# A change to a kernel

A Trainium2 kernel in raw Bass. Each change is traced through the code before it is run; then its result is given, and at the end why.

## The inputs

From the reference program:

~~~python
kernel_name = 'mk_prb_d1_jaxref_r8_d59b60'
_drawn_inputs = setup_inputs
def setup_inputs(seed: int=0):
    np.random.seed(seed)
    _w = jnp.asarray
    def _L0_attn_setup():
        import jax, jax.numpy as jnp
        import numpy as np
        N_HEADS = 16
        ROPE_BASE = 10000.0
        def _rope_tables(seq_len, d_head, dtype):
            inv_freq = 1.0 / ROPE_BASE ** (jnp.arange(0, d_head, 2, dtype=jnp.float32) / d_head)
            t = jnp.arange(seq_len, dtype=jnp.float32)
            freqs = t[:, None] * inv_freq[None, :]
            return (jnp.cos(freqs).astype(dtype), jnp.sin(freqs).astype(dtype))
        def _apply_rope(x, cos, sin):
            half = x.shape[-1] // 2
            x1, x2 = (x[..., :half], x[..., half:])
            return jnp.concatenate([x1 * cos - x2 * sin, x2 * cos + x1 * sin], axis=-1)
        key = jax.random.key(seed)
        k1, k2, k3 = jax.random.split(key, 3)
        d_model = 128
        x = jax.random.normal(k1, (2, 256, d_model), dtype=jnp.float32)
        w_qkv = jax.random.normal(k2, (d_model, 3 * d_model), dtype=jnp.float32) * d_model ** (-0.5)
        w_out = jax.random.normal(k3, (d_model, d_model), dtype=jnp.float32) * d_model ** (-0.5)
        return {'x': x, 'w_qkv': w_qkv, 'w_out': w_out}
    _L0_attn_in = _L0_attn_setup()
    def _L0_ffn_setup():
        import jax, jax.numpy as jnp
        import numpy as np
        D_MODEL = 128
        D_FF = 512
        NUM_EXPERTS = 8
        B, N = (16, 128)
        key = jax.random.key(seed)
        ks = jax.random.split(key, 7)
        s_in = 1.0 / np.sqrt(D_MODEL)
        s_ff = 1.0 / np.sqrt(D_FF)
        return {'x': jax.random.normal(ks[0], (B, N, D_MODEL), dtype=jnp.float32), 'Wr': jax.random.uniform(ks[1], (D_MODEL, NUM_EXPERTS), jnp.float32, -s_in, s_in), 'br': jax.random.uniform(ks[2], (NUM_EXPERTS,), jnp.float32, -s_in, s_in), 'W1': jax.random.uniform(ks[3], (NUM_EXPERTS, D_MODEL, D_FF), jnp.float32, -s_in, s_in), 'b1': jax.random.uniform(ks[4], (NUM_EXPERTS, D_FF), jnp.float32, -s_in, s_in), 'W2': jax.random.uniform(ks[5], (NUM_EXPERTS, D_FF, D_MODEL), jnp.float32, -s_ff, s_ff), 'b2': jax.random.uniform(ks[6], (NUM_EXPERTS, D_MODEL), jnp.float32, -s_ff, s_ff)}
    _L0_ffn_in = _L0_ffn_setup()
    _d = {'L0_attn_x': _L0_attn_in['x'], 'L0_attn_w_qkv': _L0_attn_in['w_qkv'], 'L0_attn_w_out': _L0_attn_in['w_out'], 'L0_ffn_Wr': _L0_ffn_in['Wr'], 'L0_ffn_br': _L0_ffn_in['br'], 'L0_ffn_W1': _L0_ffn_in['W1'], 'L0_ffn_b1': _L0_ffn_in['b1'], 'L0_ffn_W2': _L0_ffn_in['W2'], 'L0_ffn_b2': _L0_ffn_in['b2']}
    _x0 = _d['L0_attn_x']
    _d['L0_attn_x'] = jax.random.normal(jax.random.fold_in(jax.random.key(seed), 1), (16, 512, 128), dtype=_x0.dtype)
    del _x0
    return _d
def setup_inputs(seed=0):
    import zlib
    import numpy as np
    out = dict(_drawn_inputs(seed))
    spreads = {}
    factors = {'L0_ffn_b1': 3.023}
    for name, (base, spread) in spreads.items():
        noise = np.random.default_rng([zlib.crc32(name.encode()), seed]).standard_normal(out[name].shape)
        drawn = base * np.exp(spread * noise) if base else spread * noise
        out[name] = jnp.asarray(drawn.astype(out[name].dtype))
    for name, factor in factors.items():
        out[name] = (out[name] * factor).astype(out[name].dtype)
    return out
~~~

## The kernel

This version passes the check below. Parts that the changes do not touch are left out, as marked.

~~~python
import concourse.bass as bass
from concourse import mybir
from contextlib import ExitStack
def layernorm_attention_moe_kernel(
    nc: bass.Bass,
    x: bass.AP,
    w_qkv: bass.AP,
    w_out: bass.AP,
    Wr: bass.AP,
    br: bass.AP,
    W1: bass.AP,
    b1: bass.AP,
# ... lines 13 to 24 left out
):
# ... lines 26 to 32 left out
    B, S, D = x.shape
    E, _, F = W1.shape
    H = 16
    DH = D // H
    SCALE = float(DH) ** -0.5
    EPS = 1e-5
    TT = S // 128
    FC = F // 128
    KB = 64
    NBLK = S // KB
    PH = 4
    SLOTS = 18
    BANK = 512
# ... lines 46 to 58 left out
    GROUP_OPS = [1, 2, 2, 2, 1]
    N_MASK = 2 * 2 * sum(GROUP_OPS)
    def masked_after(half, group):
        return half * N_MASK // 2 + 2 * sum(GROUP_OPS[:group + 1])
# ... lines 63 to 70 stand in the diff
    N_PV = 2 * len(PV_PARTS)
    def row(b, off):
        return 2 * b[0] + (b[1] + off) if isinstance(b, tuple) else b + off
    def at(n_per_row, b, off, j):
        if isinstance(b, tuple):
            return b[0] * (2 * n_per_row) + ((b[1] + off) * n_per_row + j + 1)
# ... lines 77 to 84 stand in the diff
        return dram[half, 0:3 * DH, :].rearrange("(c d) (s n) -> d s c n", c=3, n=S)\
            .rearrange("d s c n -> (d s) c n")
    x_v = x.rearrange("b (t p) d -> b p t d", p=128)
    out_v = out.rearrange("b (t p) d -> b p t d", p=128)
    ctx = ExitStack()
    with ctx:
        def sb(name, shape, dt):
            return ctx.enter_context(nc.sbuf_tensor(name, shape, dt))
        def sem(name):
            return ctx.enter_context(nc.semaphore(name))
# ... lines 95 to 98 left out
        x_in = sb("x_in", [128, TT, D], fp32)
        x_res = sb("x_res", [128, TT, D], fp32)
        out_sb = sb("out_sb", [128, TT, D], fp32)
        xnT = [sb(f"xnT{i}", [128, S], fp32) for i in range(2)]
        x_sum = sb("x_sum", [128, 1], fp32)
        x_mean = sb("x_mean", [128, 1], fp32)
# ... lines 105 to 115 left out
        m_parts = sb("m_parts", [64, 2, 3, KB], bf16)
        pv_sb = sb("pv_sb", [128, 2, S], fp32)
        numer = sb("numer", [128, S], fp32)
# ... lines 119 to 124 stand in the diff
        w2_sb = [sb(f"w2_sb{i}", [128, FC, D], fp32) for i in range(2)]
        b1_sb = [sb(f"b1_sb{i}", [128, FC], fp32) for i in range(2)]
        b2_sb = [sb(f"b2_sb{i}", [128, D], fp32) for i in range(2)]
        wqkv_sb = sb("wqkv_sb", [128, 3 * D], fp32)
        w_rope_hi = sb("w_rope_hi", [128, 4, D], fp32r)
        w_rope_lo = sb("w_rope_lo", [128, 4, D], fp32r)
        xnT_hi = [sb(f"xnT_hi{i}", [128, S], fp32r) for i in range(2)]
        xnT_lo = [sb(f"xnT_lo{i}", [128, S], fp32r) for i in range(2)]
        w_out_sb = sb("w_out_sb", [128, D], fp32)
        wr_sb = sb("wr_sb", [128, E], fp32)
# ... lines 135 to 137 left out
        route_idx = sb("route_idx", [1, 8], u32)
        ident = sb("ident", [128, 128], fp32)
# ... lines 140 to 142 left out
        scores_ps = [ctx.enter_context(nc.psum_tensor(f"scores_ps{i}", [128, 2 * BANK], fp32)) for i in range(2)]
        max_ps = ctx.enter_context(nc.psum_tensor("max_ps", [128, 2 * BANK], fp32))
        pv_ps = ctx.enter_context(nc.psum_tensor("pv_ps", [128, BANK], fp32))
        misc_ps = ctx.enter_context(nc.psum_tensor("misc_ps", [128, BANK], fp32))
        table_loaded = sem("table_loaded")
        ident_loaded = sem("ident_loaded")
        const_loaded = sem("const_loaded")
# ... lines 150 to 154 left out
        res_loaded = sem("res_loaded")
# ... lines 156 to 159 left out
        xn_done = sem("xn_done")
        xnT_ps_done = sem("xnT_ps_done")
        xnT_done = sem("xnT_done")
        hi_done = sem("hi_done")
        lo_done = sem("lo_done")
        w1_hi_done = sem("w1_hi_done")
        w1_lo_done = sem("w1_lo_done")
        mean_done = sem("mean_done")
        route_ps_done = sem("route_ps_done")
        route_done = sem("route_done")
        top_done = sem("top_done")
        expert_done = sem("expert_done")
        expert_loaded = sem("expert_loaded")
        proj_done = sem("proj_done")
        rope_done = sem("rope_done")
# ... lines 175 to 178 left out
        part2_done = sem("part2_done")
# ... lines 180 to 185 left out
        m_split = sem("m_split")
# ... lines 187 to 191 left out
        v_done = sem("v_done")
        pv_done = sem("pv_done")
        pv_copied = sem("pv_copied")
        pv_written = sem("pv_written")
# ... lines 196 to 199 left out
        residual_done = sem("residual_done")
        out_done = sem("out_done")
        ffn1_done = sem("ffn1_done")
        relu_done = sem("relu_done")
        ffn2_done = sem("ffn2_done")
# ... lines 205 to 211 stand in the diff
                step(b, b % 2, lambda off, b=b: 0 <= b + off < B)
            with eng.Fori(0, (B - 4) // 2) as i:
                step((i, 1), 1, lambda off: True)
                step((i, 2), 0, lambda off: True)
            for b in range(B - 3, B + 1):
                step(b, b % 2, lambda off, b=b: 0 <= b + off < B)
        @block.sync
        def _(sp):
            sp.dma_start(x_in[:, :, :], x_v[0, :, :, :]).then_inc(x_loaded, 16)
            sp.dma_start(ident[:, :], ident_dram).then_inc(ident_loaded, 16)
            sp.dma_start(wqkv_sb[:, :], w_qkv).then_inc(const_loaded, 16)
            sp.dma_start(wr_sb[:, :], Wr).then_inc(const_loaded, 16)
            sp.dma_start(br_sb[:, :], br.rearrange("(a e) -> a e", a=1)).then_inc(const_loaded, 16)
            sp.dma_start(cosT[:, :], cos_dram).then_inc(const_loaded, 16)
# ... lines 226 to 236 left out
            def write_parts(b, qk):
                split = value(sp, at(2, b, 2, qk))
# ... lines 239 to 245 left out
            def load_stack(b, off, half, par, last_use):
                free, written = value(sp, last_use), value(sp, at(32, b, off, 31))
                if later(free):
                    sp.wait_ge(scores_done, free)
                sp.wait_ge(parts_written[half], written)
                cols = slice(half * HALF_COLS, (half + 1) * HALF_COLS)
                for g in range(2):
                    q, k = (dram[half, 0:3 * DH, g * HALF_COLS:(g + 1) * HALF_COLS].rearrange("(c d) n -> d c n", c=3)
                            for dram in (q_parts_dram, k_parts_dram))
                    for q_part, row, n in RUNS:
                        to = slice(ROW_GROUP * g + row, ROW_GROUP * g + row + n * DH)
                        sp.dma_start(k_stack[par][to, cols], k[:, 0:n, :]).then_inc(stack_loaded[half], 16)
                        sp.dma_start(q_stack[par][to, cols],
                                     q[:, q_part:q_part + 1, :].to_broadcast([DH, n, HALF_COLS]))\
                          .then_inc(stack_loaded[half], 16)
            def load_m_rows(b, off, half, par):
                sp.wait_ge(m_split, at(8, b, off, 4 * half + 3))
                for part in range(3):
                    for r in range(2):
                        col = half * HALF_COLS + 2 * S * r
                        sp.dma_start(q_stack[par][M_ROW + part:128:ROW_GROUP, col:col + 2 * S]
                                     .rearrange("g (a q) -> g a q", q=KB), m_parts[32 * r:32 * r + 32, half, part, :])\
                          .then_inc(m_rows_loaded[half], 16)
            def write_pv(half):
                sp.dma_start(pv_dram[128 * half:128 * half + 128, :], pv_sb[:, half, :]).then_inc(pv_written, 16)
            def gather(b, off):
                sp.wait_ge(pv_written, at(32, b, off, 31))
# ... lines 273 to 315 stand in the diff
                        sp.wait_ge(attn_done, first)
                    sp.wait_ge(pv_copied, second)
                    write_pv(0)
# ... lines 319 to 328 stand in the diff
        def _(pool):
            pool.memset(minus_half[:, :], -0.5).then_inc(half_ready, 1)
            pool.wait_ge(half_ready, 1)
            def fill_pads():
                pads = [(0, 8, 0.0), (64, 0, 0.0), (0, 16, 1.0), (64, 16, 0.0), (0, 24, 0.0), (64, 24, 1.0)]
                pool.wait_ge(rstd_done, 1)
                for n in range(12):
                    first, col, fill = pads[n % 6]
                    if later(v := n):
                        pool.wait_ge(pad_ready, v)
                    pool.memset(v_pad[n // 6][first:first + 64, :, :, col:col + 8], fill).then_inc(pad_ready, 1)
                pool.wait_ge(pad_ready, 12)
# ... lines 341 to 347 left out
            def mask_group(b, half, group):
# ... lines 349 to 362 left out
                pool.wait_ge(const_loaded, CONSTS)
                pool.wait_ge(masked, both)
            def rotate(b, qk):
                pool.wait_ge(rope_done, at(4, b, 2, 2 * qk + 1))
                pool.tensor_tensor(rope_a[:, qk, :], rope_a[:, qk, :], rope_b[:, qk, :], ALU.add)\
                    .then_inc(rotated, 1)
            def rest(b, qk):
                pool.wait_ge(part0_done, at(2, b, 2, qk))
                pool.tensor_tensor(rope_b[:, qk, :], rope_a[:, qk, :], parts[:, qk, 0, :], ALU.subtract)\
                    .then_inc(rest_done, 1)
            def last_part(b, qk):
                pool.wait_ge(part1_done, at(2, b, 2, qk))
                pool.tensor_tensor(parts[:, qk, 2, :], rope_b[:, qk, :], parts[:, qk, 1, :], ALU.subtract)\
# ... lines 376 to 416 stand in the diff
            act.wait_ge(half_ready, 1)
            nc.scalar.activation(x_sum[:, :], minus_half[:, 0:1], ACT.Exp).then_inc(table_loaded, 1)
            act.wait_ge(table_loaded, 1)
            def exp(b, k):
                act.wait_ge(scores_done, at(SLOTS, b, 0, k))
                last = k % 9 // 2
                if later(v := at(N_PV, b, 0, last) if k >= 9 else at(N_PV, b, -1, 5 + last)):
                    act.wait_ge(pv_done, v)
                nc.scalar.activation(probs[:, k % 9, :], scores_ps[k % 2][:, :], ACT.Exp, scale=SCALE)\
# ... lines 426 to 431 stand in the diff
                nc.scalar.activation(hT[:, c, :], misc_ps[:, :], ACT.Relu, bias=b1_sb[1 - par][:, c:c + 1])\
                  .then_inc(relu_done, 1)
            def part(b, qk, i):
                src = rope_a if i == 0 else rope_b
                act.wait_ge(rotated if i == 0 else rest_done, at(2, b, 2, qk))
                if i == 0 and qk == 0:
                    for half in range(2):
                        if later(v := at(32, b, 1, 31)):
                            act.wait_ge(parts_written[half], v)
                nc.scalar.activation(parts[:, qk, i, :], src[:, qk, :], ACT.Copy)\
                  .then_inc(part0_done if i == 0 else part1_done, 1)
            def step(b, par, has):
# ... lines 444 to 463 stand in the diff
                        for r in range(2):
                            nc.scalar.activation(
# ... lines 466 to 483 stand in the diff
            pe.wait_ge(ident_loaded, 16)
            def slot_cols(half, r, pp):
                return half * HALF_COLS + (2 * r + pp) * S
            def scores(b, par, k):
                half, chunk = k // 9, k % 9
                freed, loaded = value(pe, at(SLOTS, b, 0, k - 2)), value(pe, at(M_LOADS, b, 0, M_LOADS - 1))
                pe.wait_ge(ident_loaded, 16)
                if chunk == 0:
                    pe.wait_ge(m_rows_loaded[half], loaded)
# ... lines 493 to 496 left out
                for pp, j, col in pieces(chunk):
                    for g in range(2):
                        heads = slice(ROW_GROUP * g, ROW_GROUP * g + ROWS)
                        for r in range(2):
                            c = slot_cols(half, r, pp)
                            last = nc.tensor.matmul(
# ... lines 503 to 506 left out
            def max_scores(b, par, k):
                half, chunk = k // 9, k % 9
                freed, loaded = value(pe, at(SLOTS, b, 1, k - 1)), value(pe, at(LOADS, b, 1, LOADS - 1))
# ... lines 510 to 539 left out
            def pv(b, off, par, half, i):
# ... lines 541 to 545 left out
                for j in PV_PARTS[i]:
                    for p in range(PH):
                        ch, col = PLACE[p % 2, j]
                        col += BANK * (p // 2)
                        last = nc.tensor.matmul(pv_ps[32 * p:32 * p + 32, KB * j:S],
# ... lines 551 to 553 left out
                last.then_inc(pv_done, 1)
            def transpose_max(b, off, half):
                pe.wait_ge(row_max_done, at(16, b, off, 8 * half + 7))
                for r in range(2):
                    last = nc.tensor.matmul(misc_ps[32 * r:32 * r + 32, 0:KB],
                                            row_max[:, half, :, :].rearrange("q p i -> q (p i)"),
                                            ident[:, KB * r:KB * r + KB], start=True, stop=True)
                last.then_inc(maxT_done, 1)
            def split_product(ps, w_hi, w_lo, par):
# ... lines 563 to 608 stand in the diff
                                misc_ps[64 * r:64 * r + 64, KB * j:KB * j + KB],
                                xnT[1 - par][:, KB * j:KB * j + KB],
# ... lines 611 to 633 stand in the diff
                        pe.wait_ge(out_done, at(1, b, -2, 0))
                    pe.wait_ge(attn_done, at(1, b, -1, 0))
                    for t in range(TT):
# ... lines 637 to 654 stand in the diff
                        scores(b, par, k)
                    if has(1):
                        max_scores(b, par, k)
                    if k in PV_SLOT and has(PV_SLOT[k][0]):
                        off, half, i = PV_SLOT[k]
# ... lines 660 to 663 left out
        def _(dve):
            def order_weights():
                w_rope = hT[:, :, 0:D]
                dve.wait_ge(const_loaded, CONSTS)
                for qk in range(2):
                    for half in range(2):
                        src = wqkv_sb[:, qk * D + 64 * half:qk * D + 64 * half + 64]\
                            .rearrange("k (h d) -> k d h", d=DH)
                        plain, swapped = (w_rope[:, 2 * qk + i, 64 * half:64 * half + 64]
                                          .rearrange("k (d h) -> k d h", d=DH) for i in range(2))
                        nc.vector.tensor_copy(plain, src).then_inc(w_ready, 1)
                        nc.vector.tensor_copy(swapped[:, 0:4, :], src[:, 4:8, :]).then_inc(w_ready, 1)
                        nc.vector.tensor_copy(swapped[:, 4:8, :], src[:, 0:4, :]).then_inc(w_ready, 1)
                dve.wait_ge(w_ready, 12)
                nc.vector.tensor_copy(w_rope_hi[:, :, :], w_rope).then_inc(w_ready, 1)
                dve.wait_ge(w_ready, 13)
                nc.vector.tensor_tensor(w_rope_lo[:, :, :], w_rope, w_rope_hi[:, :, :], ALU.subtract)\
                  .then_inc(w_ready, 1)
# ... lines 682 to 696 left out
            def split_max(b, off, half):
# ... lines 698 to 700 left out
                dve.wait_ge(maxT_done, at(2, b, off, half))
                nc.vector.tensor_scalar(m_parts[:, half, 0, :], mT, -1.0, None, ALU.mult).then_inc(m_split, 1)
                dve.wait_ge(m_split, at(8, b, off, 4 * half))
                nc.vector.scalar_tensor_tensor(out=m_rest[:, :], in0=mT, scalar=-1.0, in1=m_parts[:, half, 0, :],
                                               op0=ALU.mult, op1=ALU.subtract).then_inc(m_split, 1)
                dve.wait_ge(m_split, at(8, b, off, 4 * half + 1))
                nc.vector.tensor_copy(m_parts[:, half, 1, :], m_rest[:, :]).then_inc(m_split, 1)
# ... lines 708 to 719 stand in the diff
                k, k_rest = rope_a[:, 1, :], rope_b[:, 1, :]
                dve.wait_ge(rope_done, 4)
                dve.wait_ge(rotated, 1)
                nc.vector.tensor_tensor(k, k, k_rest, ALU.add).then_inc(rotated, 1)
                dve.wait_ge(part0_done, 2)
                dve.wait_ge(rest_done, 1)
                nc.vector.tensor_tensor(k_rest, k, parts[:, 1, 0, :], ALU.subtract).then_inc(rest_done, 1)
                dve.wait_ge(part1_done, 2)
                dve.wait_ge(part2_done, 1)
# ... lines 729 to 742 stand in the diff
                    dve.wait_ge(expert_loaded, v)
                nc.vector.max_index(route_idx[:, :], route_max[:, :], route[:, :]).then_inc(expert_done, 1)
            def reciprocals(b, quarter):
# ... lines 746 to 749 left out
            def normalise(b):
                dve.wait_ge(recip_done, at(4, b, -1, 3))
                nc.vector.tensor_tensor(numer[:, :], numer[:, :], denom[:, :], ALU.mult).then_inc(attn_done, 1)
            def ln_stats(b):
                dve.wait_ge(x_loaded, at(16, b, 3, 15))
                for t in range(TT):
                    nc.vector.bn_stats(stats[:, t, :], x_in[:, t, :]).then_inc(stats_done, 1)
                for t in range(TT):
                    done = value(dve, at(TT, b, 3, t))
                    dve.wait_ge(x_loaded, 16)
                    dve.wait_ge(stats_done, done)
                    nc.vector.bn_aggr(mean_var[:, t, :], stats[:, t, :]).then_inc(aggr_done, 1)
                dve.wait_ge(aggr_done, at(TT, b, 3, TT - 1))
                nc.vector.tensor_scalar(var_eps[:, :], mean_var[:, :, 1], EPS, None, ALU.add).then_inc(var_done, 1)
            def ln_apply(b):
                dve.wait_ge(rstd_done, at(1, b, 3, 0))
                for t in range(TT):
                    nc.vector.tensor_scalar(x_in[:, t, :], x_in[:, t, :], mean_var[:, t, 0:1], rstd[:, t:t + 1],
                                            ALU.subtract, ALU.mult).then_inc(xn_done, 1)
            def step(b, par, has):
# ... lines 770 to 817 stand in the diff
_OUTS = [((16, 512, 128), 'float32')]
def _constants():
    import numpy as np
    from concourse import mybir
    bf16 = mybir.dt.np(mybir.dt.bfloat16)
    S, DH, KB, MASKED = 512, 8, 64, -1e30
    ident = np.eye(128, dtype=np.float32)
# ... lines 825 to 858 left out
~~~

## The check

Each version is built for the chip and then run in the instruction-level simulator with its race detector on. The run must end, and the outputs must be finite and agree with the reference within bounds. A version can fail by a data race, a semaphore race, a deadlock, NaN or inf, wrong values, a read of memory that it has not written, or a refusal by the build. The simulator fills memory that was never written with NaN and refuses most reads of bytes that still belong to an earlier tile.

## Change 1, to the kernel above

~~~diff
--- before.py
+++ after.py
@@ -63,8 +63,9 @@
     PV_PARTS = [[0], [1, 7], [2, 6], [3, 5], [4]]
     PV_SLOT = {5: (0, 0, 0), 6: (0, 0, 1), 8: (0, 0, 2), 10: (0, 0, 3), 12: (0, 0, 4),
                14: (0, 1, 0), 15: (0, 1, 1), 17: (0, 1, 2), 1: (-1, 1, 3), 3: (-1, 1, 4)}
-    RECIP_SLOTS = [7, 8, 9, 10]
-    FFN_SLOTS = [8, 9, 10, 12]
+    RECIP_SLOTS = [7, 8, 10, 10]
+    FFN_SLOTS = [5, 6, 7, 8]
+    FFN2_SLOTS = {9: [0], 10: [1, 2], 11: [3]}
     LOADS = 16 * 2 * 2 * len(RUNS)
     M_LOADS = 16 * 2 * 3
     CONSTS = 15 * 16
@@ -77,8 +78,10 @@
         return min((b + off) * n_per_row + j + 1, B * n_per_row)
     def later(value):
         return not isinstance(value, int) or value > 0
-    def proj_slot(b, i):
-        return (1, 2, 2, 2)[i] if b == -2 else 3 + i
+    def projections(b, k):
+        if k == 17:
+            return [(3, i) for i in range(4)] if b == -3 else [(3, 0)]
+        return [(2, k + 1)] if k <= 2 and b != -2 else []
     def value(eng, v):
         return v if isinstance(v, int) else eng.to_reg(v)
     def parts_view(dram, half):
@@ -119,6 +122,7 @@
         denom = sb("denom", [128, S], fp32)
         hT = sb("hT", [128, FC, S], fp32)
         ffn = [sb(f"ffn{i}", [128, TT, D], fp32) for i in range(2)]
+        resid = sb("resid", [128, TT, D], fp32)
         w1_sb = sb("w1_sb", [128, F], fp32)
         w1_hi = sb("w1_hi", [128, F], fp32r)
         w1_lo = sb("w1_lo", [128, F], fp32r)
@@ -205,7 +209,7 @@
         ffn_done = sem("ffn_done")
         stored = sem("stored")
         def proj_bank(b, i):
-            return scores_ps[i // 2][:, BANK * (i % 2):BANK * (i % 2) + BANK] if b == -2 else misc_ps[:, :]
+            return scores_ps[i // 2][:, BANK * (i % 2):BANK * (i % 2) + BANK] if b == -3 else misc_ps[:, :]
         block = ctx.enter_context(nc.Block())
         def rows(eng, step):
             for b in range(-3, 1):
@@ -273,43 +277,47 @@
                 src = pv_dram.rearrange("(a e r) n -> e a r n", e=2, r=16)
                 for e, dst in enumerate((numer, denom)):
                     sp.dma_start(dst[:, :], src[e]).then_inc(gathered, 16)
+            def load_experts(b, par):
+                first, second = value(sp, at(1, b, 1, 0)), value(sp, at(1, b, 3, 0))
+                split = value(sp, at(1, b, 2, 0)) if b != -3 else None
+                sp.wait_ge(const_loaded, CONSTS)
+                if later(first):
+                    sp.wait_ge(ffn_done, first)
+                sp.wait_ge(expert_done, second)
+                if split is not None:
+                    sp.wait_ge(w1_lo_done, split)
+                e = sp.value_load(route_idx[0:1, 0:1], min_val=0, max_val=E - 1)
+                sp.dma_start(w1_sb[:, :], W1[e, :, :]).then_inc(expert_loaded, 16)
+                sp.dma_start(w2_sb[1 - par][:, :, :], W2[e, :, :].rearrange("(c p) d -> p c d", p=128))\
+                  .then_inc(expert_loaded, 16)
+                with nc.allow_non_contiguous_dma(reason="a bias value per partition"):
+                    sp.dma_start(b1_sb[1 - par][:, :], b1[e, :].rearrange("(c p) -> p c", p=128))\
+                      .then_inc(expert_loaded, 16)
+                    sp.dma_start(b2_sb[1 - par][:, :], b2[e, :].unsqueeze(0).to_broadcast([128, D]))\
+                      .then_inc(expert_loaded, 16)
             def step(b, par, has):
-                if has(1):
-                    load_stack(b, 1, 1, 1 - par, at(SLOTS, b, -1, 17))
                 if has(3) and b != -3:
                     sp.wait_ge(xnT_ps_done, at(1, b, 2, 0))
                     sp.dma_start(x_in[:, :, :], x_v[row(b, 3), :, :, :]).then_inc(x_loaded, 16)
+                if has(1):
+                    load_stack(b, 1, 1, 1 - par, at(SLOTS, b, -1, 17))
+                if has(-1):
+                    sp.wait_ge(pv_copied, at(2, b, -1, 1))
+                    write_pv(1)
                 if has(0):
                     load_m_rows(b, 0, 1, par)
                 if has(-1):
-                    sp.wait_ge(pv_copied, at(2, b, -1, 1))
-                    write_pv(1)
                     gather(b, -1)
-                if has(2):
-                    first, second = value(sp, at(1, b, 0, 0)), value(sp, at(1, b, 2, 0))
-                    split = value(sp, at(1, b, 1, 0)) if b != -2 else None
-                    sp.wait_ge(const_loaded, CONSTS)
-                    if later(first):
-                        sp.wait_ge(ffn_done, first)
-                    sp.wait_ge(expert_done, second)
-                    if split is not None:
-                        sp.wait_ge(w1_lo_done, split)
-                    e = sp.value_load(route_idx[0:1, 0:1], min_val=0, max_val=E - 1)
-                    sp.dma_start(w1_sb[:, :], W1[e, :, :]).then_inc(expert_loaded, 16)
-                    sp.dma_start(w2_sb[par][:, :, :], W2[e, :, :].rearrange("(c p) d -> p c d", p=128))\
-                      .then_inc(expert_loaded, 16)
-                    with nc.allow_non_contiguous_dma(reason="a bias value per partition"):
-                        sp.dma_start(b1_sb[par][:, :], b1[e, :].rearrange("(c p) -> p c", p=128))\
-                          .then_inc(expert_loaded, 16)
-                        sp.dma_start(b2_sb[par][:, :], b2[e, :].unsqueeze(0).to_broadcast([128, D]))\
-                          .then_inc(expert_loaded, 16)
                 if has(2):
                     for qk in range(2):
                         write_parts(b, qk)
+                    load_stack(b, 2, 0, par, at(SLOTS, b, 0, 8))
+                if has(0):
+                    if later(v := at(1, b, -1, 0)):
+                        sp.wait_ge(residual_done, v)
+                    sp.dma_start(x_res[:, :, :], x_v[row(b, 0), :, :, :]).then_inc(res_loaded, 16)
                 if has(1):
                     load_m_rows(b, 1, 0, 1 - par)
-                if has(2):
-                    load_stack(b, 2, 0, par, at(SLOTS, b, 0, 8))
                 if has(0):
                     first, second = value(sp, at(1, b, -1, 0)), value(sp, at(2, b, 0, 0))
                     if later(first):
@@ -319,10 +327,8 @@
                 if has(-1):
                     sp.wait_ge(out_done, at(1, b, -1, 0))
                     sp.dma_start(out_v[row(b, -1), :, :, :], out_sb[:, :, :]).then_inc(stored, 16)
-                if has(0):
-                    if later(v := at(16, b, -1, 15)):
-                        sp.wait_ge(stored, v)
-                    sp.dma_start(x_res[:, :, :], x_v[row(b, 0), :, :, :]).then_inc(res_loaded, 16)
+                if has(3):
+                    load_experts(b, par)
             rows(sp, step)
             sp.wait_ge(stored, 16 * B)
         @block.gpsimd
@@ -376,41 +382,44 @@
                     .then_inc(part2_done, 1)
             def step(b, par, has):
                 for k in range(SLOTS):
-                    if k == 2 and has(2):
-                        pool.wait_ge(hi_done, at(1, b, 2, 0))
-                        pool.tensor_tensor(xnT_lo[par][:, :], xnT[par][:, :], xnT_hi[par][:, :], ALU.subtract)\
-                            .then_inc(lo_done, 1)
+                    if k == 1 and has(2):
+                        rotate(b, 0)
+                    if k == 3 and has(2):
+                        rest(b, 0)
+                        if b != -2:
+                            rotate(b, 1)
                     if k == 4 and has(-1):
                         added, loaded = value(pool, at(1, b, -1, 0)), value(pool, at(16, b, -1, 15))
+                        taken = value(pool, at(1, b, -2, 0))
                         pool.wait_ge(const_loaded, CONSTS)
                         pool.wait_ge(ffn_done, added)
                         pool.wait_ge(res_loaded, loaded)
-                        ffn_sum = ffn[1 - par][:, :, :]
-                        pool.tensor_tensor(ffn_sum, ffn_sum, x_res[:, :, :], ALU.add).then_inc(residual_done, 1)
+                        if later(taken):
+                            pool.wait_ge(out_done, taken)
+                        pool.tensor_tensor(resid[:, :, :], ffn[1 - par][:, :, :], x_res[:, :, :], ALU.add)\
+                            .then_inc(residual_done, 1)
                     if k == 5 and has(2):
-                        rotate(b, 0)
-                    if k == 7 and has(2):
-                        rest(b, 0)
-                        if b != -2:
-                            rotate(b, 1)
-                    if k == 9 and has(2):
                         last_part(b, 0)
                         if b != -2:
                             rest(b, 1)
-                    if k == 11 and has(2) and b != -2:
-                        last_part(b, 1)
-                    if k == 14 and has(3):
+                    if k == 6 and has(3):
                         pool.wait_ge(var_done, at(1, b, 3, 0))
                         pool.tensor_tensor(rstd[:, :], var_eps[:, :], minus_half[:, :], ALU.pow)\
                             .then_inc(rstd_done, 1)
-                    if k == 15 and has(2):
+                    if k == 7 and has(2) and b != -2:
+                        last_part(b, 1)
+                    if k == 11 and has(2):
                         pool.wait_ge(w1_hi_done, at(1, b, 2, 0))
                         pool.tensor_tensor(w1_lo[:, :], w1_sb[:, :], w1_hi[:, :], ALU.subtract)\
                             .then_inc(w1_lo_done, 1)
+                    if k == 16 and has(3):
+                        pool.wait_ge(hi_done, at(1, b, 3, 0))
+                        pool.tensor_tensor(xnT_lo[1 - par][:, :], xnT[1 - par][:, :], xnT_hi[1 - par][:, :],
+                                           ALU.subtract).then_inc(lo_done, 1)
                     if k in GROUP_SLOT and has(0):
                         mask_group(b, *GROUP_SLOT[k])
-                if b == -3:
-                    fill_pads()
+                    if k == 7 and b == -3:
+                        fill_pads()
             rows(pool, step)
         @block.scalar
         def _(act):
@@ -426,6 +435,8 @@
                   .then_inc(exp_done, 1)
             def copy_pv(b, off, half):
                 act.wait_ge(pv_done, at(N_PV, b, off, 5 * half + 4))
+                if later(v := at(32, b, off - 1, 31)):
+                    act.wait_ge(pv_written, v)
                 nc.scalar.activation(pv_sb[:, half, :], pv_ps[:, :], ACT.Copy).then_inc(pv_copied, 1)
             def relu(b, par, c):
                 act.wait_ge(ffn1_done, at(FC, b, 1, c))
@@ -444,20 +455,11 @@
                 for k in range(SLOTS):
                     if has(0):
                         exp(b, k)
-                    if k == 0 and has(2):
-                        if later(v := at(1, b, 1, 0)):
-                            act.wait_ge(mean_done, v)
-                        act.wait_ge(xnT_ps_done, at(1, b, 2, 0))
-                        nc.scalar.activation(xnT[par][:, :], misc_ps[:, :], ACT.Identity, accum_out=x_sum[:, :])\
-                          .then_inc(xnT_done, 1)
-                    if k == 1 and has(2):
-                        act.wait_ge(xnT_done, at(1, b, 2, 0))
-                        nc.scalar.activation(xnT_hi[par][:, :], xnT[par][:, :], ACT.Copy).then_inc(hi_done, 1)
+                    if k == 2 and has(2):
+                        part(b, 0, 0)
                     if k == 3 and has(-1):
                         copy_pv(b, -1, 1)
-                    if k == 6 and has(2):
-                        part(b, 0, 0)
-                    if k == 7 and has(1):
+                    if k == 3 and has(1):
                         if b == -1:
                             act.wait_ge(pad_ready, 12)
                         act.wait_ge(v_ps_done, at(1, b, 1, 0))
@@ -466,18 +468,27 @@
                                 v_pad[1 - par][64 * r:64 * r + 64, :, :, 8 * r:8 * r + 8],
                                 misc_ps[64 * r:64 * r + 64, :].rearrange("k (j p d) -> k j p d", j=NBLK, d=DH),
                                 ACT.Copy).then_inc(v_done, 1)
-                    if k == 8 and has(2):
+                    if k == 4 and has(2):
                         part(b, 0, 1)
                         part(b, 1, 0)
                     if k in FFN_SLOTS and has(1):
                         relu(b, par, FFN_SLOTS.index(k))
+                    if k == 6 and has(2):
+                        part(b, 1, 1)
                     if k == 10 and has(2):
-                        part(b, 1, 1)
+                        act.wait_ge(expert_loaded, at(64, b, 2, 63))
+                        nc.scalar.activation(w1_hi[:, :], w1_sb[:, :], ACT.Copy).then_inc(w1_hi_done, 1)
                     if k == 12 and has(0):
                         copy_pv(b, 0, 0)
-                    if k == 14 and has(2):
-                        act.wait_ge(expert_loaded, at(64, b, 2, 63))
-                        nc.scalar.activation(w1_hi[:, :], w1_sb[:, :], ACT.Copy).then_inc(w1_hi_done, 1)
+                    if k == 14 and has(3):
+                        if later(v := at(1, b, 2, 0)):
+                            act.wait_ge(mean_done, v)
+                        act.wait_ge(xnT_ps_done, at(1, b, 3, 0))
+                        nc.scalar.activation(xnT[1 - par][:, :], misc_ps[:, :], ACT.Identity, accum_out=x_sum[:, :])\
+                          .then_inc(xnT_done, 1)
+                    if k == 15 and has(3):
+                        act.wait_ge(xnT_done, at(1, b, 3, 0))
+                        nc.scalar.activation(xnT_hi[1 - par][:, :], xnT[1 - par][:, :], ACT.Copy).then_inc(hi_done, 1)
             rows(act, step)
         @block.tensor
         def _(pe):
@@ -563,46 +574,25 @@
                 nc.tensor.matmul(ps, w_hi, xnT_hi[par][:, :], start=True, stop=False)
                 nc.tensor.matmul(ps, w_hi, xnT_lo[par][:, :], start=False, stop=False)
                 return nc.tensor.matmul(ps, w_lo, xnT_hi[par][:, :], start=False, stop=True)
-            def project(b, par, i, has):
+            def project(b, off, par, i):
                 if i == 0:
-                    pe.wait_ge(lo_done, at(1, b, 2, 0))
-                    if b == -2:
+                    pe.wait_ge(lo_done, at(1, b, off, 0))
+                    if b == -3:
                         pe.wait_ge(w_ready, 14)
                     else:
-                        pe.wait_ge(route_done, at(1, b, 2, 0))
-                elif b != -2:
-                    pe.wait_ge(rope_done, at(4, b, 2, i - 1))
+                        pe.wait_ge(route_done, at(1, b, off, 0))
+                elif b != -3:
+                    pe.wait_ge(rope_done, at(4, b, off, i - 1))
                 split_product(proj_bank(b, i), w_rope_hi[:, i, :], w_rope_lo[:, i, :], par).then_inc(proj_done, 1)
             def misc(b, par, k, has):
-                if k == 0 and has(2):
-                    if later(v := at(1, b, 0, 0)):
-                        pe.wait_ge(ffn_done, v)
-                    pe.wait_ge(xn_done, at(TT, b, 2, TT - 1))
-                    for t in range(TT):
-                        last = nc.tensor.transpose(misc_ps[:, 128 * t:128 * t + 128], x_in[:, t, :], ident[:, :])
-                    last.then_inc(xnT_ps_done, 1)
-                if k == 1 and has(0):
-                    pe.wait_ge(xnT_done if has(2) else ffn_done, at(1, b, 2 if has(2) else 0, 0))
-                    transpose_max(b, 0, 1)
-                if k == 2 and b == -2:
-                    pe.wait_ge(const_loaded, CONSTS)
-                if k == 2 and has(2):
-                    if later(v := at(8, b, 0, 5)):
-                        pe.wait_ge(m_split, v)
-                    else:
-                        pe.wait_ge(xnT_done, at(1, b, 2, 0))
-                    pe.wait_ge(mean_done, at(1, b, 2, 0))
-                    nc.tensor.matmul(misc_ps[0:1, 0:E], x_mean[:, :], wr_sb[:, :], start=True, stop=True)\
-                      .then_inc(route_ps_done, 1)
-                if has(2):
-                    for i in range(4):
-                        if proj_slot(b, i) == k:
-                            project(b, par, i, has)
-                if k == 7 and has(1):
+                for off, i in projections(b, k):
+                    if has(off):
+                        project(b, off, par if off == 2 else 1 - par, i)
+                if k == 3 and has(1):
                     if has(2):
                         pe.wait_ge(rope_done, at(4, b, 2, 3))
-                    elif later(v := at(8, b, 0, 5)):
-                        pe.wait_ge(m_split, v)
+                    elif later(v := at(1, b, -2, 0)):
+                        pe.wait_ge(out_done, v)
                     for j in range(NBLK):
                         for r in range(2):
                             last = nc.tensor.matmul(
@@ -611,23 +601,40 @@
                                 wqkv_sb[:, 2 * D:3 * D].rearrange("k (h r c) -> k h r c", r=2, c=2 * DH)[:, :, r, :],
                                 start=True, stop=True)
                     last.then_inc(v_ps_done, 1)
+                if k == 4 and has(0):
+                    if has(1):
+                        pe.wait_ge(v_done, at(2, b, 1, 1))
+                    else:
+                        pe.wait_ge(out_done, at(1, b, -2, 0))
+                    transpose_max(b, 0, 1)
                 if k in FFN_SLOTS and has(1):
                     c = FFN_SLOTS.index(k)
                     if c == 0:
-                        pe.wait_ge(v_done, at(2, b, 1, 1))
+                        if has(0):
+                            pe.wait_ge(m_split, at(8, b, 0, 5))
+                        else:
+                            pe.wait_ge(v_done, at(2, b, 1, 1))
                         pe.wait_ge(w1_lo_done, at(1, b, 1, 0))
-                    if c in (1, 2):
+                    else:
                         pe.wait_ge(relu_done, at(FC, b, 1, c - 1))
-                    if c == 3:
-                        pe.wait_ge(m_split, at(8, b, 1, 1))
                     split_product(misc_ps[:, :], w1_hi[:, 128 * c:128 * c + 128], w1_lo[:, 128 * c:128 * c + 128],
                                   1 - par).then_inc(ffn1_done, 1)
-                if k == 11 and has(1):
-                    pe.wait_ge(relu_done, at(FC, b, 1, 2))
+                if k in FFN2_SLOTS and has(1):
+                    if k == 9:
+                        pe.wait_ge(relu_done, at(FC, b, 1, FC - 1))
+                    for t in FFN2_SLOTS[k]:
+                        for c in range(FC):
+                            last = nc.tensor.matmul(misc_ps[:, 128 * t:128 * t + 128],
+                                                    hT[:, c, 128 * t:128 * t + 128], w2_sb[1 - par][:, c, :],
+                                                    start=(c == 0), stop=(c == FC - 1))
+                    if k == 11:
+                        last.then_inc(ffn2_done, 1)
+                if k == 12 and has(1):
+                    pe.wait_ge(ffn_done, at(1, b, 1, 0))
                     transpose_max(b, 1, 0)
                 if k == 13 and has(-1):
                     if has(1):
-                        pe.wait_ge(relu_done, at(FC, b, 1, FC - 1))
+                        pe.wait_ge(m_split, at(8, b, 1, 1))
                     elif has(0):
                         pe.wait_ge(m_split, at(8, b, 0, 5))
                     else:
@@ -637,18 +644,23 @@
                         last = nc.tensor.matmul(misc_ps[:, 128 * t:128 * t + 128], numer[:, 128 * t:128 * t + 128],
                                                 w_out_sb[:, :], start=True, stop=True)
                     last.then_inc(proj_out_done, 1)
-                if k in (15, 16, 17) and has(1):
-                    if k == 15:
-                        pe.wait_ge(relu_done, at(FC, b, 1, FC - 1))
-                        if has(-1):
-                            pe.wait_ge(out_done, at(1, b, -1, 0))
-                    for t in {15: [0], 16: [1, 2], 17: [3]}[k]:
-                        for c in range(FC):
-                            last = nc.tensor.matmul(misc_ps[:, 128 * t:128 * t + 128],
-                                                    hT[:, c, 128 * t:128 * t + 128], w2_sb[1 - par][:, c, :],
-                                                    start=(c == 0), stop=(c == FC - 1))
-                    if k == 17:
-                        last.then_inc(ffn2_done, 1)
+                if k == 14 and has(3):
+                    if has(-1):
+                        pe.wait_ge(out_done, at(1, b, -1, 0))
+                    elif has(1):
+                        pe.wait_ge(m_split, at(8, b, 1, 1))
+                    elif has(2):
+                        pe.wait_ge(route_done, at(1, b, 2, 0))
+                    pe.wait_ge(xn_done, at(TT, b, 3, TT - 1))
+                    for t in range(TT):
+                        last = nc.tensor.transpose(misc_ps[:, 128 * t:128 * t + 128], x_in[:, t, :], ident[:, :])
+                    last.then_inc(xnT_ps_done, 1)
+                if k == 15 and has(3):
+                    if b == -3:
+                        pe.wait_ge(const_loaded, CONSTS)
+                    pe.wait_ge(mean_done, at(1, b, 3, 0))
+                    nc.tensor.matmul(misc_ps[0:1, 0:E], x_mean[:, :], wr_sb[:, :], start=True, stop=True)\
+                      .then_inc(route_ps_done, 1)
             def step(b, par, has):
                 for k in range(SLOTS):
                     if has(0):
@@ -708,12 +720,11 @@
                 dve.wait_ge(m_split, at(8, b, off, 4 * half + 2))
                 nc.vector.tensor_tensor(m_parts[:, half, 2, :], m_rest[:, :], m_parts[:, half, 1, :],
                                         ALU.subtract).then_inc(m_split, 1)
-            def rope(b, i):
-                dve.wait_ge(proj_done, at(4, b, 2, i))
+            def rope(b, off, i):
+                dve.wait_ge(proj_done, at(4, b, off, i))
                 dst, table = ((rope_a, cosT), (rope_b, sinT))[i % 2]
-                if i % 2:
-                    if later(v := at(2, b, 1, i // 2)):
-                        dve.wait_ge(part2_done, v)
+                if later(v := at(2, b, off - 1, i // 2)):
+                    dve.wait_ge(part2_done, v)
                 nc.vector.tensor_tensor(dst[:, i // 2, :], proj_bank(b, i), table[:, :], ALU.mult)\
                   .then_inc(rope_done, 1)
             def first_k_parts():
@@ -729,14 +740,14 @@
                 nc.vector.tensor_tensor(parts[:, 1, 2, :], k_rest, parts[:, 1, 1, :], ALU.subtract)\
                   .then_inc(part2_done, 1)
             def router(b):
-                dve.wait_ge(route_ps_done, at(1, b, 2, 0))
+                dve.wait_ge(route_ps_done, at(1, b, 3, 0))
                 nc.vector.tensor_tensor(route[:, :], misc_ps[0:1, 0:E], br_sb[:, :], ALU.add)\
                   .then_inc(route_done, 1)
-                done = value(dve, at(1, b, 2, 0))
+                done = value(dve, at(1, b, 3, 0))
                 dve.wait_ge(const_loaded, CONSTS)
                 dve.wait_ge(route_done, done)
                 nc.vector.max(route_max[:, :], route[:, :]).then_inc(top_done, 1)
-                loaded = value(dve, at(64, b, 1, 63))
+                loaded = value(dve, at(64, b, 2, 63))
                 dve.wait_ge(const_loaded, CONSTS)
                 dve.wait_ge(top_done, done)
                 if later(v := loaded):
@@ -770,48 +781,50 @@
                 for k in range(SLOTS):
                     if has(1):
                         block_maxima(b, k)
-                    if k == 0 and has(0):
+                    for off, i in projections(b, k):
+                        if has(off):
+                            rope(b, off, i)
+                    if k == 3 and has(0):
                         row_maxima(b, 0, 1)
-                    if k == 1 and has(2):
-                        dve.wait_ge(xnT_done, at(1, b, 2, 0))
-                        nc.vector.tensor_scalar(x_mean[:, :], x_sum[:, :], 1.0 / S, None, ALU.mult)\
-                          .then_inc(mean_done, 1)
-                    if k == 1 and has(0):
+                    if k == 4 and has(0):
                         split_max(b, 0, 1)
-                    if k == 2 and has(2):
-                        router(b)
-                    if has(2):
-                        for i in range(4):
-                            if proj_slot(b, i) == k:
-                                rope(b, i)
-                    if k == 8 and b == -2:
+                    if k == 4 and b == -2:
                         first_k_parts()
+                    if k == 5 and has(3):
+                        ln_stats(b)
+                    if k == 6 and has(3):
+                        ln_apply(b)
+                    if k == 6 and b == -3:
+                        order_weights()
                     if has(-1):
                         for quarter in [n for n in range(4) if RECIP_SLOTS[n] == k]:
                             reciprocals(b, quarter)
                     if k == 9 and has(1):
                         row_maxima(b, 1, 0)
                     if k == 11 and has(1):
+                        dve.wait_ge(ffn2_done, at(1, b, 1, 0))
+                        if later(v := at(1, b, -1, 0)):
+                            dve.wait_ge(residual_done, v)
+                        nc.vector.tensor_tensor(ffn[1 - par][:, :, :],
+                                                misc_ps[:, :].rearrange("p (t d) -> p t d", d=D),
+                                                b2_sb[1 - par][:, :].unsqueeze(1).to_broadcast([128, TT, D]),
+                                                ALU.add).then_inc(ffn_done, 1)
+                    if k == 12 and has(1):
                         split_max(b, 1, 0)
                     if k == 12 and has(-1):
                         normalise(b)
                     if k == 13 and has(-1):
                         dve.wait_ge(proj_out_done, at(1, b, -1, 0))
                         dve.wait_ge(residual_done, at(1, b, -1, 0))
+                        if later(v := at(16, b, -2, 15)):
+                            dve.wait_ge(stored, v)
                         nc.vector.tensor_tensor(out_sb[:, :, :], misc_ps[:, :].rearrange("p (t d) -> p t d", d=D),
-                                                ffn[1 - par][:, :, :], ALU.add).then_inc(out_done, 1)
-                    if k == 14 and has(3):
-                        ln_stats(b)
+                                                resid[:, :, :], ALU.add).then_inc(out_done, 1)
                     if k == 15 and has(3):
-                        ln_apply(b)
-                    if k == 15 and b == -3:
-                        order_weights()
-                    if k == 17 and has(1):
-                        dve.wait_ge(ffn2_done, at(1, b, 1, 0))
-                        nc.vector.tensor_tensor(ffn[1 - par][:, :, :],
-                                                misc_ps[:, :].rearrange("p (t d) -> p t d", d=D),
-                                                b2_sb[1 - par][:, :].unsqueeze(1).to_broadcast([128, TT, D]),
-                                                ALU.add).then_inc(ffn_done, 1)
+                        dve.wait_ge(xnT_done, at(1, b, 3, 0))
+                        nc.vector.tensor_scalar(x_mean[:, :], x_sum[:, :], 1.0 / S, None, ALU.mult)\
+                          .then_inc(mean_done, 1)
+                        router(b)
             rows(dve, step)
 _INS = ['L0_attn_x', 'L0_attn_w_qkv', 'L0_attn_w_out', 'L0_ffn_Wr', 'L0_ffn_br', 'L0_ffn_W1', 'L0_ffn_b1',
         'L0_ffn_W2', 'L0_ffn_b2']
~~~

### Trace

1. Hunks in order.
- Tables: `RECIP_SLOTS`, `FFN_SLOTS` and new `FFN2_SLOTS` retime FFN and reciprocals.
- `projections(b, k)` replaces `proj_slot`.
- `resid` is a new 2048-byte SBUF tile. `proj_bank` keys on b == -3.
- SP: `load_experts` for row b+3 goes last in the step; x_in, write_pv(1), x_res and load_stack(b,2,0) are reordered.
- Pool: rotate/rest/last_part earlier, residual into `resid`, rstd at 6, w1_lo at 11, xnT_lo at 16, fill_pads at 7.
- ACT: copy_pv gains a `pv_written` wait; xnT/hi at 14/15 for b+3; v copy at 3; w1_hi at 10.
- PE: all `misc_ps` users reordered.
- - DVE: rope, LN, router, FFN add and split_max retimed; the output add stays at slot 13, reads `resid` and gains a `stored` wait.

2. Start. With B = 16 the steps are b = -3..0, six loop trips covering 1..12, then 13..16. At b=-3, par=1, slot 17 gives (3,0)..(3,3) with `1 - par` = 0, row 0's parity. Each product has its own bank of `scores_ps`; rope waits `proj_done`, and `part2_done` targets are -1 and 0, so they are skipped. `order_weights` at slot 6 gives w_ready 14, and its `const_loaded` wait covers cosT. Scores first overwrite these banks at b=0, behind the stack loads that descend from rope_done.

3. Middle trip on misc_ps, whose readers are on other engines:
- slots 0..2 project i waits `rope_done` of i-1, and i=0 ran at 17 after `route_done`;
- slot 3 v waits `rope_done` j=3;
- slot 4 transpose waits `v_done`;
- slot 5 waits `m_split` at(8,b,0,5), the second and last reader of mT;
- slots 6..8 wait the previous relu, and slot 9 waits the last one;
- slot 12 waits `ffn_done`; slot 13 waits `m_split` at(8,b,1,1); slot 14 waits `out_done`;
- slot 15 waits `mean_done`, which follows xnT_done; slot 17 waits `route_done`.
Each bank handover has a wait, so the PSUM collision the Trainium skill's PSUM page describes does not arise.

4. Edge trips for the same bank. b=-2, slot 14: `route_done` 1. b=-1, slot 5: `v_done`; slot 14: m_split 2. b=14, slot 3: has(2) is false, and out_done at(1,14,-2,0)=13 covers row 12, written at slot 13 of step 13. b=15, slot 4: out_done 14, the last use in step 14. b=16, slot 13 reaches the visible `out_done` wait for row 14. All close.

5. Does the v copy, moved from slot 7 to 3, hit live v_pad? v_pad[1-par] is also row b-1's, whose last PV product is slot 3. In the same slot ACT first runs `copy_pv(b, -1, 1)`, waiting for pv_done 10 of that row. The old reader is finished by then.

6. xnT[1-par] is rewritten at slot 14 for row b+3. The last PE readers for b+1 are v (slot 3) for xnT and ffn1 (5..8) for xnT_hi and xnT_lo. ACT has passed every `ffn1_done` in its relus. Pool's xnT_lo waits `hi_done`, behind the same. x_in reload waits xnT_ps_done of row b+2, done in the previous step.

7. Experts. `load_experts` at b waits ffn_done row b+1, w1_lo_done row b+2 and expert_done row b+3. w2/b1/b2[1-par] were last read for row b+1, ending at that ffn_done. At b=-3 no w1_lo wait is needed. w1_hi at slot 10 follows relu 3, hence all ffn1 reads; w1_lo follows w1_hi_done. route_idx is rewritten only after expert_loaded of row b+2, which follows SP's register load.

8. ffn and resid. The ffn[1-par] write for row b+1 lands on row b-1's tile; `residual_done` at(1,b,-1,0) precedes it. Pool's write of resid waits out_done b-2, the reader of the old contents. x_res reload waits residual_done b-1. out_sb waits stored 16(b-1). At loop trip i=0, b=1, the off -2 targets are 2i·n+0, so zero rather than negative.

9. rope_a/rope_b. Slot 17 writes rope_a[:,0] for b+3 after part2_done row b+2 qk 0. `if i % 2` was removed, so i=2 also waits for row b+1's qk 1. In b=-2, `first_k_parts` at DVE slot 4 needs Pool slots 1, 3, 5 and ACT 2, 4, 6. Pool slot 6 needs DVE slot 5, but Pool 5 precedes it and ACT has no DVE wait before slot 6 in that step. No cycle.

10. Steady cycle search. DVE 6 ← Pool 6 ← Pool 5 ← ACT 4 ← Pool 3 ← ACT 2 ← Pool 1 ← DVE 0. DVE 7 ← gather ← load_m_rows ← DVE 4 ← PE 4 ← ACT 3 ← PE 3 ← DVE 2. PE 17 ← Pool 16 ← ACT 15, 14 ← PE 14 ← DVE 13 ← PE 13 ← DVE 12. PE 15 ← DVE 15 ← ACT 14. Every edge goes back in slot or down in one. SP ends on out_done (13) and expert_done (15), and nothing before slot 15 of that step needs what SP issues behind them. GROUP_SLOT and the mask waits are left out; masks at or before their PV slot add no cycle.

11. `load_stack(b, 2, 0)` now comes before `load_m_rows(b, 1, 0)`. At b=-1 its scores_done target is -9, no wait. Can row 1's increments of stack_loaded[0] meet PE's wait for row 0? `write_parts(-1, 0)` first waits part2_done of row 1, which needs projection 1 of slot 0, issued after max_scores slot 0. Provided that call makes the wait (its lines are left out), it has already passed. In later steps scores_done slot 8 does this too. The DRAM reuse waits in write_parts are left out; the relative order of those DMAs is unchanged.

12. pv. copy_pv(b,-1,1) waits 32(b-1) and copy_pv(b,0,0) waits 32b; gather has already demanded each total before the next write is issued, so no other increment can meet them. Gather overwrites numer after SP's earlier out_done wait for row b-2, which covers PE's read. write_pv(0) still waits attn_done.

13. row_maxima(b,0,1) now follows block_maxima 0..3. The buffers are in left-out lines; half 0's reduction likewise runs after half 1's first chunk, and row_max has a half axis. This is a residual doubt. Space: +2048 bytes, total not formable. Pool's new add has SBUF operands only, so the bar on PSUM operands for Pool does not touch it.

14. Forecast: a pass. The riskiest new access is the early v_pad write, closed by `act.wait_ge(pv_done, at(N_PV, b, off, 5 * half + 4))`. Remaining doubt lies in the unseen block-maxima buffers, mask waits and register or space budgets.

Verdict before the run: it passes the check (chance of passing: 86 in 100).

### Result

The version passed the check.

## Why change 1 passed

A near version failed with a data race:

~~~text
RaceCondition: Single-core race (core 0)
WRITE(pv_sb) without proper synchronization with prior op READ(pv_sb) that updates pv_written to 464, but this WRITE only waited on pv_written >= 448. The prior op is SDMA packets on HWDGE queue of SP (qSPDynamicHW) engines 0,1,2,3,4,5,6,7,8,9,10,11,12,13,14,15 (#818 on engine 0).
Prior Instruction I-686 :  SP DMACopy wait:S[pv_copied]>=29 out=[dt.float32@pv_dram_set:[[512, 128], [1, 512]]] in=[dt.float32@pv_sb_set:[[1024, 128], [1, 512]]] queue=qSPDynamicHW mode=Copy oob_is_err=True cce_op=AluOpType.bypass single_packet=False ant_dge_precooked=True  update:S[pv_written]+=16
[cut]
~~~

From that version to this one:

~~~diff
--- before.py
+++ after.py
@@ -436,4 +436,6 @@
             def copy_pv(b, off, half):
                 act.wait_ge(pv_done, at(N_PV, b, off, 5 * half + 4))
+                if later(v := at(32, b, off - 1, 31)):
+                    act.wait_ge(pv_written, v)
                 nc.scalar.activation(pv_sb[:, half, :], pv_ps[:, :], ACT.Copy).then_inc(pv_copied, 1)
             def relu(b, par, c):
~~~

The easiest place to break is the reuse of `pv_sb`. Half 0 is one buffer, and an SP DMA reads it.

In the near version, the DMA that waits `pv_copied` 29 stores row 14's half 0 and brings `pv_written` to 464 = 29 × 16. The next copy into that half is row 15's, in step 15. It was ordered only behind 448, which is rows 0 to 13.

The added wait gives `at(32, 15, -1, 31)` = 480, so both of row 14's stores have finished. For half 1, row 15's copy runs in step 16 and also gets 480. The rule, from the message and the code, is that ACT may overwrite only once it is ordered after the reading DMA's completion, here through that DMA's full count.

In middle steps DVE's reciprocals, which follow the gather, probably gate PE through the maxima. In step 15 `has(1)` is false and that path ends.

The passing kernel had `sp.wait_ge(stored, v)` at the end of step 14, on an output store issued after row 14's half 0 store. That likely protected it: the Trainium skill's DMA page says that each engine's increment lands after its earlier writes, and both are 128-partition DMAs. Change 1 moved this wait to DVE slot 13, after the copy.

On a chip. No chip run of this version is shown, and a pass in the simulator leaves that open.

The trace in hindsight. The forecast was right. Step 12 came nearest, with correct totals 32(b-1) and 32b. It asked only whether other increments could meet the wait, never whether the copy overwrites a tile that a DMA still reads. Step 8 saw the `stored` wait for `out_sb` but missed what its removal from SP exposed.

Step 9 makes one false claim: "ACT has no DVE wait before slot 6 in that step". At b=-2, `part(b, 1, 0)` in slot 4 waits `rotated` 2, and the second increment comes from DVE's `first_k_parts`. That increment needs only `rope_done` 4 and `rotated` 1, so no cycle follows.

Steps 11 and 13 rested on left-out lines; the pass settles their doubts for the simulator only.

To carry over. When a retiming moves a wait on a later DMA from the issuing queue to another engine, check which earlier DMAs' source buffers that wait also protected. Do so above all in the last steps, where the other work that ordered them is absent.
